# A change to a kernel

A Trainium2 kernel in Tile for eight cores. Each change is traced through the code before it is run; then its result is given, and at the end why.

## The inputs

From the reference program:

~~~python
kernel_name = 'mk_vit_tower_d1_tok_img1024_r4_5c4c7e'
~~~

The reference program's inputs, by name, type and shape, before any split over the cores:

~~~text
x: bfloat16 [64, 3, 224, 224]
L0_tok_W: bfloat16 [768, 256]
L0_attn_Wq_down: bfloat16 [256, 1024]
L0_attn_Wk_down: bfloat16 [256, 1024]
L0_attn_Wv_down: bfloat16 [256, 1024]
L0_attn_Wq_up_c: bfloat16 [64, 8]
L0_attn_Wq_up_e: bfloat16 [64, 8]
L0_attn_Wk_up_c: bfloat16 [64, 8]
L0_attn_Wk_up_e: bfloat16 [64, 8]
L0_attn_Wv_up: bfloat16 [64, 16]
L0_attn_Wc: bfloat16 [256, 256]
L0_ffn_w1: bfloat16 [1024, 256]
L0_ffn_b1: bfloat16 [1024]
L0_ffn_w2: bfloat16 [256, 1024]
L0_ffn_b2: bfloat16 [256]
~~~

## The kernel

This version passes the check below. Lines that stand in the diff are not repeated here, as marked.

~~~python
import numpy as np
import ml_dtypes
# ... lines 3 to 8 stand in the diff
AX = mybir.AxisListType
T = 196
NI = 8
PAIR = 2 * T
NG = NI // 2
# ... lines 14 to 19 stand in the diff
    bf = ml_dtypes.bfloat16
    ident = np.eye(128, dtype=np.float32)
    q = np.arange(128)[:, None]
    k = np.arange(128)[None, :]
    mask = np.where(k > q, -1e30, 0.0).astype(np.float32)
    mask4 = np.tile(mask, (1, 4))
    sel = np.zeros((128, 4, 128), np.float32)
    for g in range(4):
        for t in range(4):
            sel[32 * g + t, t, :] = -1.0
    gm = np.zeros((128, 128), np.float32)
    for g in range(4):
        b = 32 * g
        for d in range(8):
            gm[b + d, b + d] = 1.0
            for src in (8, 16):
                for dst in (8, 16):
                    gm[b + src + d, b + dst + d] = 1.0
    ones = np.full((128, 128), 1.0 / 256, np.float32)
    cen = np.zeros((128, 2, 256), np.float32)
    for c in range(2):
# ... lines 41 to 60 stand in the diff
        tc.tile_pool(name="const", bufs=1) as cp,
        tc.tile_pool(name="wk", bufs=2) as wk,
        tc.tile_pool(name="dram", bufs=1, space=bass.MemoryType.DRAM) as dp,
# ... lines 64 to 98 stand in the diff
            nc.gpsimd.memset(ut[:], 0.0)
            for hh in range(2):
                rows = slice(64 * hh, 64 * hh + 64)
                o = 32 * hh
                nc.gpsimd.dma_start(out=ut[rows, o : o + 8], in_=ins[f"L0_attn_W{n}_up_c"][:, :])
                nc.gpsimd.dma_start(out=ut[rows, o + 8 : o + 16], in_=ins[f"L0_attn_W{n}_up_e"][:, :])
                e = ut[rows, o + 8 : o + 16].rearrange("p (i two) -> p i two", two=2)
                r = ut[rows, o + 16 : o + 24].rearrange("p (i two) -> p i two", two=2)
                nc.gpsimd.tensor_scalar(r[:, :, 0], e[:, :, 1], -1.0, None, ALU.mult)
                nc.gpsimd.tensor_copy(r[:, :, 1], e[:, :, 0])
            u[n] = ut
        ut = cp.tile([128, 32], BF, name="uv")
        nc.gpsimd.memset(ut[:], 0.0)
# ... lines 112 to 117 stand in the diff
        nc.scalar.dma_start(out=w1n[:], in_=ins["L0_ffn_w1"].rearrange("(k p) d -> p k d", p=128))
        w2n = su.tile([128, 2, 1024], BF, name="w2n")
        nc.scalar.dma_start(out=w2n[:], in_=ins["L0_ffn_w2"].rearrange("(k p) h -> p k h", p=128))
        b1b = cp.tile([128, 8], BF, name="b1b")
        with nc.allow_non_contiguous_dma(reason="small bias"):
            nc.gpsimd.dma_start(out=b1b[:], in_=ins["L0_ffn_b1"].rearrange("(k p) -> p k", p=128))
        b1 = cp.tile([128, 8], F32, name="b1")
        nc.gpsimd.tensor_copy(b1[:], b1b[:])
        b2 = cp.tile([128, 256], BF, name="b2")
# ... lines 127 to 151 stand in the diff
        for n, width in (("q", 64), ("k", 64), ("v", 32)):
            wdt = su.tile([128, 8, 256], BF, name="wdt", bufs=2)
            for i in range(2):
# ... lines 155 to 162 stand in the diff
                    nc.tensor.matmul(
                        ps[:, j * width : (j + 1) * width],
                        wdt[:, j, i * 128 : (i + 1) * 128],
                        u[n][:],
                        start=True,
                        stop=True,
                    )
# ... lines 170 to 201 stand in the diff
                    nc.tensor.matmul(
                        ps[:, 0:n], cen[:, c, m * 128 : (m + 1) * 128], src(c), start=(c == 0), stop=(c == 1)
                    )
                nc.scalar.activation(sq[:, m, 0:n], ps[:, 0:n], ACTF.Square)
                hc.append(ps)
# ... lines 207 to 218 stand in the diff
                for f2 in range(2):
                    f = 2 * fp + f2
                    for a in range(4):
                        nc.tensor.transpose(
                            ps[:, f2, a * 98 : (a + 1) * 98],
# ... lines 224 to 231 stand in the diff
                    nc.tensor.matmul(
# ... lines 233 to 245 stand in the diff
                            ps[:, 0:PAIR], wf[n][:, c, t * 128 : (t + 1) * 128], zt[:, c, :], start=(c == 0), stop=(c == 1)
                        )
                    nc.vector.tensor_tensor(dst[:, t, :], ps[:, 0:PAIR], tab[:], op=ALU.mult)
# ... lines 249 to 435 stand in the diff
~~~

## The check

Each version is built for the chip and then run in the instruction-level simulator with its race detector on. The run must end, and the outputs must be finite and agree with the reference within bounds. A version can fail by a data race, a semaphore race, a deadlock, NaN or inf, wrong values, a read of memory that it has not written, or a refusal by the build. The simulator fills memory that was never written with NaN and refuses most reads of bytes that still belong to an earlier tile. Tile gives a tile its slot at its first write; tiles of one tag take their slots in the order in which the code first writes them, while other ready work may be reordered; a deadlock over slots is found when the kernel is built.

## Change 1, to the kernel above

~~~diff
--- before.py
+++ after.py
@@ -3,6 +3,7 @@
 import concourse.bass as bass
 from concourse import mybir
 BF = mybir.dt.bfloat16
+FH = mybir.dt.float16
 F32 = mybir.dt.float32
 ACTF = mybir.ActivationFunctionType
 ALU = mybir.AluOpType
@@ -14,6 +15,9 @@
 NTOK = NI * T
 TT = 112
 EPS = 1e-5
+SHIFT = 24.0
+L_HI = float(np.exp(80.0))
+L_LO = float(np.exp(-74.0))
 def input_shard_spec():
     return {"x": (("core_a", "core_b", "hbm"), None, None, None)}
 def _constants():
@@ -41,20 +45,21 @@
         for p in range(128):
             cen[p, c, :] = -1.0 / 256
             cen[p, c, c * 128 + p] += 1.0
-    bfc = np.concatenate(
-        [ident, mask4, sel.reshape(128, -1), gm, ones, cen.reshape(128, -1)], axis=1
-    ).astype(bf)
+    bfc = np.concatenate([ident, mask4, ones, cen.reshape(128, -1)], axis=1).astype(bf)
+    neg = np.full((128, 128), -0.5, np.float32)
+    fhc = np.concatenate([sel.reshape(128, -1), gm, neg, ident], axis=1).astype(np.float16)
     inv = 1.0 / 10000.0 ** (np.arange(0, 8, 2, dtype=np.float32) / 8)
     fr = np.arange(T, dtype=np.float32)[:, None] * inv[None, :]
     emb = np.concatenate([fr, fr], axis=-1).T
     slot = np.concatenate([np.ones((8, T)), np.cos(emb), np.sin(emb), np.zeros((8, T))], axis=0)
     tab = np.tile(np.tile(slot, (4, 1)), (1, 2)).astype(np.float32)
-    return bfc, tab
+    return bfc, fhc, tab
 def kernel(tc, ins, outs):
     nc = tc.nc
     out = outs[0]
     x = ins["x"]
-    bfc_np, tab_np = _constants()
+    bfc_np, fhc_np, tab_np = _constants()
+    fhc_d = nc.inline_tensor(fhc_np, name="fhc")
     bfc_d = nc.inline_tensor(bfc_np, name="bfc")
     tab_d = nc.inline_tensor(tab_np, name="ropetab")
     with (
@@ -64,35 +69,40 @@
         tc.tile_pool(name="mm", bufs=4, space=bass.MemoryType.PSUM) as mm,
         tc.tile_pool(name="sps", bufs=2, space=bass.MemoryType.PSUM) as sps,
     ):
-        nc.scalar.preload_act_table_set("natural_log_exp_and_others")
         su_cm = tc.tile_pool(name="setup", bufs=1)
         su = su_cm.__enter__()
+        nc.scalar.preload_act_table_set("natural_log_exp_and_others")
         xs = []
-        for g in range(NG):
-            t = su.tile([96, 14, 224], BF, name="xs", bufs=3)
-            for bc in range(6):
-                b, c = 2 * g + bc // 3, bc % 3
+        def load_x(g):
+            t = su.tile([96, 14, 224], BF, name="xs", bufs=2)
+            for b in range(2):
                 nc.sync.dma_start(
-                    out=t[16 * bc : 16 * bc + 16],
-                    in_=x[b, c].rearrange("(py i) w -> i py w", i=16),
+                    out=t[48 * b : 48 * b + 48],
+                    in_=x[2 * g + b].rearrange("c (py i) w -> c i py w", i=16),
                 )
             xs.append(t)
+        load_x(0)
         bfc = cp.tile([128, bfc_np.shape[1]], BF, name="bfc")
         nc.scalar.dma_start(out=bfc[:], in_=bfc_d[:])
-        tab = cp.tile([128, PAIR], F32, name="tab")
-        nc.scalar.dma_start(out=tab[:], in_=tab_d[:])
         ident = bfc[:, 0:128]
         mask4 = bfc[:, 128:640]
-        sel = bfc[:, 640:1152].rearrange("p (t k) -> p t k", t=4)
-        gmat = bfc[:, 1152:1280]
-        ones = bfc[:, 1280:1408]
-        cen = bfc[:, 1408:1920].rearrange("p (c f) -> p c f", c=2)
-        wtok = cp.tile([128, 6, 256], BF, name="wtok")
-        nc.scalar.dma_start(out=wtok[:], in_=ins["L0_tok_W"].rearrange("(k p) h -> p k h", p=128))
+        ones = bfc[:, 640:768]
+        cen = bfc[:, 768:1280].rearrange("p (c f) -> p c f", c=2)
         wd = {}
         for n in "qkv":
             wd[n] = su.tile([128, 2, 1024], BF, name=f"wd{n}")
             nc.scalar.dma_start(out=wd[n][:], in_=ins[f"L0_attn_W{n}_down"].rearrange("(k p) h -> p k h", p=128))
+        load_x(1)
+        wtok = cp.tile([128, 6, 256], BF, name="wtok")
+        nc.scalar.dma_start(out=wtok[:], in_=ins["L0_tok_W"].rearrange("(k p) h -> p k h", p=128))
+        fhc = cp.tile([128, fhc_np.shape[1]], FH, name="fhc")
+        nc.scalar.dma_start(out=fhc[:], in_=fhc_d[:])
+        sel = fhc[:, 0:512].rearrange("p (t k) -> p t k", t=4)
+        gmat = fhc[:, 512:640]
+        neg = fhc[:, 640:768]
+        identh = fhc[:, 768:896]
+        tab = cp.tile([128, PAIR], F32, name="tab")
+        nc.scalar.dma_start(out=tab[:], in_=tab_d[:])
         u = {}
         for n in "qk":
             ut = cp.tile([128, 64], BF, name=f"u{n}")
@@ -112,6 +122,8 @@
         for hh in range(2):
             nc.gpsimd.dma_start(out=ut[64 * hh : 64 * hh + 64, 16 * hh : 16 * hh + 16], in_=ins["L0_attn_Wv_up"][:, :])
         u["v"] = ut
+        load_x(2)
+        load_x(3)
         wc = cp.tile([128, 2, 256], BF, name="wc")
         nc.scalar.dma_start(out=wc[:], in_=ins["L0_attn_Wc"].rearrange("(k p) h -> p k h", p=128))
         w1n = su.tile([128, 8, 256], BF, name="w1n")
@@ -127,25 +139,31 @@
         nc.gpsimd.dma_start(out=b2[:], in_=ins["L0_ffn_b2"].rearrange("(o d) -> o d", o=1).to_broadcast([128, 256]))
         eps = cp.tile([128, 1], F32, name="eps")
         nc.gpsimd.memset(eps[:], EPS)
-        vaug = [cp.tile([128, 2, 16, 17], BF, name=f"vaug{i}") for i in range(2)]
-        mrep = [cp.tile([128, 2, 4, 32], BF, name=f"mrep{i}") for i in range(2)]
-        for i in range(2):
-            nc.gpsimd.memset(vaug[i][:], 1.0)
-            nc.gpsimd.memset(mrep[i][:], 0.0)
+        nshift = cp.tile([128, 1], F32, name="nshift")
+        nc.gpsimd.memset(nshift[:], -SHIFT)
+        onec = cp.tile([128, 1], F32, name="onec")
+        nc.gpsimd.memset(onec[:], 1.0)
+        vaug = [cp.tile([128, 2, 16, 17], BF, name=f"vaug{i}") for i in range(NI)]
+        for i in range(NI):
+            nc.gpsimd.memset(vaug[i][:, :, :, 16], 1.0)
+        rcall = cp.tile([128, NG, 2, 2, 16], F32, name="rcall")
+        nc.gpsimd.memset(rcall[:], 1.0)
+        qas = [cp.tile([128, 4, PAIR], FH, name=f"qa{g}") for g in range(NG)]
+        kas = [cp.tile([128, 4, PAIR], FH, name=f"ka{g}") for g in range(NG)]
+        hts = [cp.tile([128, 2, PAIR], BF, name=f"ht{g}") for g in range(NG)]
         h1t = cp.tile([128, 2, NTOK], BF, name="h1t")
         z2t = cp.tile([128, 2, NTOK], BF, name="z2t")
-        hsc = dp.tile([NG, 96, 3136], BF, name="scr")
+        hsc = [dp.tile([96, 3136], BF, name=f"scr{g}") for g in range(NG)]
         xtok = []
         for g in range(NG):
             xp = su.tile([96, 3136], BF, name="xp", bufs=2)
-            nc.vector.tensor_copy(
-                xp[:].rearrange("p (j py px) -> p j py px", j=16, py=14),
-                xs[g][:].rearrange("p py (px j) -> p j py px", j=16),
-            )
-            nc.sync.dma_start(out=hsc[g], in_=xp[:])
-            t = su.tile([98, 4, 768], BF, name="xtok", bufs=3)
+            xpv = xp[:].rearrange("p (j py px) -> p j py px", j=16, py=14)
+            xsv = xs[g][:].rearrange("p py (px j) -> p j py px", j=16)
+            nc.vector.tensor_copy(xpv, xsv)
+            nc.sync.dma_start(out=hsc[g][:], in_=xp[:])
+            t = su.tile([98, 4, 768], BF, name="xtok", bufs=2)
             nc.sync.dma_start(
-                out=t[:], in_=hsc[g].rearrange("p f -> (p f)").rearrange("(a p f) -> p a f", a=4, f=768)
+                out=t[:], in_=hsc[g][:].rearrange("p f -> (p f)").rearrange("(a p f) -> p a f", a=4, f=768)
             )
             xtok.append(t)
         wf = {}
@@ -155,8 +173,8 @@
                 ps = mm.tile([128, 8, 128], BF, name="mmt", tag="mm")
                 for j in range(8):
                     nc.tensor.transpose(ps[:, j, :], wd[n][:, i, j * 128 : (j + 1) * 128], ident)
-                nc.scalar.copy(wdt[:, :, i * 128 : (i + 1) * 128], ps[:])
-            wf[n] = cp.tile([128, 2, 8 * width], BF, name=f"wf{n}")
+                (nc.scalar.copy if i else nc.vector.tensor_copy)(wdt[:, :, i * 128 : (i + 1) * 128], ps[:])
+            wf[n] = cp.tile([128, 2, 8 * width], FH, name=f"wf{n}")
             for i in range(2):
                 ps = mm.tile([128, 512], F32, name="mmt", tag="mm")
                 for j in range(8):
@@ -170,32 +188,33 @@
                 nc.scalar.activation(
                     wf[n][:, i, :], ps[:, 0 : 8 * width], ACTF.Copy, scale=0.25 if n == "q" else 1.0
                 )
-        alpha1 = cp.tile([128, 8], F32, name="alpha1")
-        nc.vector.tensor_reduce(alpha1[:], w1n[:], AX.X, ALU.add, apply_absolute_value=True)
-        nc.vector.tensor_scalar(alpha1[:], alpha1[:], 1.0 / 256, None, ALU.mult)
-        alpha2 = cp.tile([128, 2], F32, name="alpha2")
-        nc.vector.tensor_reduce(alpha2[:], w2n[:], AX.X, ALU.add, apply_absolute_value=True)
-        nc.vector.tensor_scalar(alpha2[:], alpha2[:], 1.0 / 1024, None, ALU.mult)
-        s1 = su.tile([128, 8, 256], BF, name="s1")
-        nc.scalar.activation(s1[:], w1n[:], ACTF.Sign)
-        s2 = su.tile([128, 2, 1024], BF, name="s2")
-        nc.scalar.activation(s2[:], w2n[:], ACTF.Sign)
-        for i in range(2):
-            nc.gpsimd.tensor_scalar(s2[:, i, :], s2[:, i, :], alpha2[:, i : i + 1], None, ALU.mult)
         w1t = cp.tile([128, 2, 1024], BF, name="w1t")
         w2t = cp.tile([128, 8, 256], BF, name="w2t")
-        for i in range(2):
-            ps = mm.tile([128, 8, 128], BF, name="mmt", tag="mm")
-            for j in range(8):
-                nc.tensor.transpose(ps[:, j, :], s1[:, j, i * 128 : (i + 1) * 128], ident)
-            nc.scalar.copy(w1t[:, i, :], ps[:].rearrange("p j f -> p (j f)"))
-            ps = mm.tile([128, 8, 128], BF, name="mmt", tag="mm")
-            for j in range(8):
-                nc.tensor.transpose(ps[:, j, :], s2[:, i, j * 128 : (j + 1) * 128], ident)
-            nc.scalar.copy(w2t[:, :, i * 128 : (i + 1) * 128], ps[:])
+        alpha1 = cp.tile([128, 8], F32, name="alpha1")
+        alpha2 = cp.tile([128, 2], F32, name="alpha2")
+        def binarize():
+            nc.vector.tensor_reduce(alpha1[:], w1n[:], AX.X, ALU.add, apply_absolute_value=True)
+            nc.vector.tensor_scalar(alpha1[:], alpha1[:], 1.0 / 256, None, ALU.mult)
+            nc.vector.tensor_reduce(alpha2[:], w2n[:], AX.X, ALU.add, apply_absolute_value=True)
+            nc.vector.tensor_scalar(alpha2[:], alpha2[:], 1.0 / 1024, None, ALU.mult)
+            s1 = su.tile([128, 8, 256], BF, name="s1")
+            nc.scalar.activation(s1[:], w1n[:], ACTF.Sign)
+            s2 = su.tile([128, 2, 1024], BF, name="s2")
+            nc.scalar.activation(s2[:], w2n[:], ACTF.Sign)
+            for i in range(2):
+                nc.gpsimd.tensor_scalar(s2[:, i, :], s2[:, i, :], alpha2[:, i : i + 1], None, ALU.mult)
+            for i in range(2):
+                ps = mm.tile([128, 8, 128], BF, name="mmt", tag="mm")
+                for j in range(8):
+                    nc.tensor.transpose(ps[:, j, :], s1[:, j, i * 128 : (i + 1) * 128], ident)
+                nc.vector.tensor_copy(w1t[:, i, :], ps[:].rearrange("p j f -> p (j f)"))
+                ps = mm.tile([128, 8, 128], BF, name="mmt", tag="mm")
+                for j in range(8):
+                    nc.tensor.transpose(ps[:, j, :], s2[:, i, j * 128 : (j + 1) * 128], ident)
+                nc.vector.tensor_copy(w2t[:, :, i * 128 : (i + 1) * 128], ps[:])
         def layernorm(src, n, zdst):
             hc = []
-            sq = wk.tile([128, 2, 448], BF, name="sq", bufs=2)
+            sq = wk.tile([128, 2, PAIR], BF, name="sq", bufs=2)
             for m in range(2):
                 ps = mm.tile([128, 512], F32, name="mmt", tag="mm")
                 for c in range(2):
@@ -207,12 +226,14 @@
             var = mm.tile([128, 512], F32, name="mmt", tag="mm")
             for m in range(2):
                 nc.tensor.matmul(var[:, 0:n], ones, sq[:, m, 0:n], start=(m == 0), stop=(m == 1))
-            rstd = wk.tile([128, 448], F32, name="rstd", bufs=2)
+            rstd = wk.tile([128, PAIR], F32, name="rstd", bufs=2)
             nc.scalar.activation(rstd[:, 0:n], var[:, 0:n], ACTF.Ln, bias=eps[:])
             nc.scalar.activation(rstd[:, 0:n], rstd[:, 0:n], ACTF.Exp, scale=-0.5)
             for m in range(2):
                 nc.vector.tensor_tensor(zdst[:, m, 0:n], hc[m][:, 0:n], rstd[:, 0:n], op=ALU.mult)
-        for g in range(NG):
+        prods = {}
+        def front(g):
+            qa, ka, ht = qas[g], kas[g], hts[g]
             xt = wk.tile([128, 6, PAIR], BF, name="xt", bufs=2)
             for fp in range(3):
                 ps = mm.tile([128, 2, PAIR], BF, name="mmt", tag="mm")
@@ -224,8 +245,7 @@
                             xtok[g][:, a, f * 128 : (f + 1) * 128],
                             ident[0:98, 0:98],
                         )
-                nc.scalar.copy(xt[:, 2 * fp : 2 * fp + 2, :], ps[:])
-            ht = wk.tile([128, 2, PAIR], BF, name="ht", bufs=2)
+                nc.vector.tensor_copy(xt[:, 2 * fp : 2 * fp + 2, :], ps[:])
             for m in range(2):
                 ps = mm.tile([128, 512], F32, name="mmt", tag="mm")
                 for f in range(6):
@@ -233,13 +253,12 @@
                         ps[:, 0:PAIR], wtok[:, f, m * 128 : (m + 1) * 128], xt[:, f, :], start=(f == 0), stop=(f == 5)
                     )
                 nc.scalar.copy(ht[:, m, :], ps[:, 0:PAIR])
-            zt = wk.tile([128, 2, PAIR], BF, name="zt", bufs=2)
+            zt = wk.tile([128, 2, PAIR], FH, name="zt", bufs=2)
             layernorm(lambda c: ht[:, c, :], PAIR, zt)
-            qa = wk.tile([128, 4, PAIR], BF, name="qa", bufs=2)
-            kt = wk.tile([128, 4, PAIR], BF, name="kt", bufs=2)
-            ka = wk.tile([128, 4, PAIR], BF, name="ka", bufs=2)
+            kt = wk.tile([128, 4, PAIR], FH, name="kt", bufs=2)
+            pr = wk.tile([128, 4, PAIR], FH, name="pr", bufs=2)
             for t in range(4):
-                for n, dst in (("q", qa), ("k", kt)):
+                for n, dst in (("k", kt), ("q", qa)):
                     ps = mm.tile([128, 512], F32, name="mmt", tag="mm")
                     for c in range(2):
                         nc.tensor.matmul(
@@ -249,187 +268,215 @@
                 ps = mm.tile([128, 512], F32, name="mmt", tag="mm")
                 nc.tensor.matmul(ps[:, 0:PAIR], gmat, kt[:, t, :], start=True, stop=True)
                 nc.scalar.copy(ka[:, t, :], ps[:, 0:PAIR])
-            yt = wk.tile([128, 2, PAIR], BF, name="yt", bufs=2)
+                tmp = wk.tile([128, PAIR], FH, name="tmp", bufs=2)
+                nc.vector.scalar_tensor_tensor(tmp[:], qa[:, t, :], 1.6, ka[:, t, :], op0=ALU.mult, op1=ALU.add)
+                nc.vector.tensor_tensor(pr[:, t, :], tmp[:], qa[:, t, :], op=ALU.mult)
             for im in range(2):
+                va = vaug[2 * g + im]
                 o = im * T
-                va, mr = vaug[im], mrep[im]
                 ps = mm.tile([128, 2, 256], F32, name="mmt", tag="mm")
                 for kk, (k0, kn) in enumerate(((0, 128), (128, 68))):
                     for c in range(2):
                         nc.tensor.matmul(
                             ps[0:kn, kk, :], zt[:, c, o + k0 : o + k0 + kn], wf["v"][:, c, :], start=(c == 0), stop=(c == 1)
                         )
-                    nc.scalar.copy(
-                        va[0:kn, kk, :, 0:16], ps[0:kn, kk, :].rearrange("p (h d) -> p h d", h=16)
-                    )
-                for gp in range(2):
+                    nc.scalar.copy(va[0:kn, kk, :, 0:16], ps[0:kn, kk, :].rearrange("p (h d) -> p h d", h=16))
+            prods[g] = pr
+        def row_max(g, im):
+            qa, ka, o = qas[g], kas[g], im * T
+            mr = wk.tile([128, 2, 4, 32], FH, name="mr", bufs=1)
+            nc.gpsimd.memset(mr[:], 0.0)
+            for gp in range(2):
+                s = sps.tile([128, 2, 512], F32, name="s", tag="s")
+                for a in range(2):
+                    nc.tensor.matmul(s[:, a, :], ident, mask4, start=True, stop=False, skip_group_check=True)
+                for t in range(4):
+                    for a in range(2):
+                        r = slice(32 * (2 * gp + a), 32 * (2 * gp + a) + 32)
+                        nc.tensor.matmul(
+                            s[:, a, t * 128 : (t + 1) * 128], qa[r, t, o : o + 128], ka[r, t, o : o + 128],
+                            start=False, stop=True, skip_group_check=True,
+                        )
+                nc.vector.reduce_max(
+                    mr[:, 0, 2 * gp : 2 * gp + 2, 0:4], s[:].rearrange("p a (t k) -> p a t k", t=4), axis=AX.X
+                )
+                for tp in range(2):
                     s = sps.tile([128, 2, 512], F32, name="s", tag="s")
-                    for a in range(2):
-                        nc.tensor.matmul(s[:, a, :], ident, mask4, start=True, stop=False, skip_group_check=True)
-                    for t in range(4):
+                    for t2 in range(2):
+                        t = 2 * tp + t2
                         for a in range(2):
                             r = slice(32 * (2 * gp + a), 32 * (2 * gp + a) + 32)
                             nc.tensor.matmul(
-                                s[:, a, t * 128 : (t + 1) * 128],
-                                qa[r, t, o : o + 128],
-                                ka[r, t, o : o + 128],
-                                start=False,
-                                stop=True,
-                                skip_group_check=True,
+                                s[0:68, a, t2 * T : (t2 + 1) * T], qa[r, t, o + 128 : o + T], ka[r, t, o : o + T],
+                                start=(t2 == 0), stop=False, skip_group_check=True,
                             )
+                    for a in range(2):
+                        nc.tensor.matmul(
+                            s[0:68, a, 0 : 2 * T].rearrange("p (t k) -> p t k", t=2)[:, :, 128:T],
+                            ident[0:68, 0:68],
+                            mask4[0:68].rearrange("p (t k) -> p t k", t=4)[:, 0:2, 0:68],
+                            start=False, stop=True, skip_group_check=True,
+                        )
                     nc.vector.reduce_max(
-                        mr[:, 0, 2 * gp : 2 * gp + 2, 0:4], s[:].rearrange("p a (t k) -> p a t k", t=4), axis=AX.X
-                    )
-                for gp in range(2):
-                    for tp in range(2):
-                        s = sps.tile([128, 2, 512], F32, name="s", tag="s")
-                        for t2 in range(2):
-                            t = 2 * tp + t2
-                            for a in range(2):
-                                r = slice(32 * (2 * gp + a), 32 * (2 * gp + a) + 32)
-                                nc.tensor.matmul(
-                                    s[0:68, a, t2 * T : (t2 + 1) * T],
-                                    qa[r, t, o + 128 : o + T],
-                                    ka[r, t, o : o + T],
-                                    start=(t2 == 0),
-                                    stop=False,
-                                    skip_group_check=True,
-                                )
-                        for a in range(2):
-                            nc.tensor.matmul(
-                                s[0:68, a, 0 : 2 * T].rearrange("p (t k) -> p t k", t=2)[:, :, 128:T],
-                                ident[0:68, 0:68],
-                                mask4[0:68].rearrange("p (t k) -> p t k", t=4)[:, 0:2, 0:68],
-                                start=False,
-                                stop=True,
-                                skip_group_check=True,
-                            )
-                        nc.vector.reduce_max(
-                            mr[0:68, 1, 2 * gp : 2 * gp + 2, 2 * tp : 2 * tp + 2],
-                            s[0:68, :, 0 : 2 * T].rearrange("p a (t k) -> p a t k", t=2),
-                            axis=AX.X,
-                        )
-                mt = wk.tile([128, T], BF, name="mt", bufs=2)
-                ps = mm.tile([128, 1024], BF, name="mmt", tag="mm")
-                nc.tensor.transpose(ps[:, 0:128], mr[:, 0].rearrange("p g t -> p (g t)"), ident)
-                nc.tensor.transpose(ps[:, 128:T], mr[0:68, 1].rearrange("p g t -> p (g t)"), ident[0:68, 0:68])
-                nc.vector.tensor_copy(mt[:], ps[:, 0:T])
-                p0 = wk.tile([128, 2, 2, 2, 2, T], BF, name="p0", bufs=2)
-                p1 = wk.tile([128, 2, 2, 4, 68], BF, name="p1", bufs=2)
-                for gp in range(2):
-                    for tp in range(2):
-                        s = sps.tile([128, 2, 512], F32, name="s", tag="s")
-                        for t2 in range(2):
-                            t = 2 * tp + t2
-                            for a in range(2):
-                                r = slice(32 * (2 * gp + a), 32 * (2 * gp + a) + 32)
-                                dst = s[:, a, t2 * T : (t2 + 1) * T]
-                                nc.tensor.matmul(dst, ka[r, t, o : o + 128], qa[r, t, o : o + T], start=True, stop=False, skip_group_check=True)
-                            for a in range(2):
-                                r = slice(32 * (2 * gp + a), 32 * (2 * gp + a) + 32)
-                                dst = s[:, a, t2 * T : (t2 + 1) * T]
-                                nc.tensor.matmul(dst, sel[r, t, :], mt[r, :], start=False, stop=True, skip_group_check=True)
-                        pv = p0[:, gp, tp]
-                        nc.scalar.activation(
-                            pv, s[:, :, 0 : 2 * T].rearrange("p a (t k) -> p a t k", t=2), ACTF.Exp
-                        )
-                        pm = pv.rearrange("p a t k -> p (a t) k")[:, :, 0:128]
-                        nc.gpsimd.affine_select(
-                            pm, pm, pattern=[[0, 4], [1, 128]], compare_op=ALU.is_ge, fill=0.0, base=0, channel_multiplier=-1
-                        )
-                    s = sps.tile([128, 2, 512], F32, name="s", tag="s")
-                    for t in range(4):
-                        for a in range(2):
-                            r = slice(32 * (2 * gp + a), 32 * (2 * gp + a) + 32)
-                            dst = s[0:68, a, t * 68 : (t + 1) * 68]
-                            nc.tensor.matmul(dst, ka[r, t, o + 128 : o + T], qa[r, t, o + 128 : o + T], start=True, stop=False, skip_group_check=True)
-                        for a in range(2):
-                            r = slice(32 * (2 * gp + a), 32 * (2 * gp + a) + 32)
-                            dst = s[0:68, a, t * 68 : (t + 1) * 68]
-                            nc.tensor.matmul(dst, sel[r, t, 0:68], mt[r, 128:T], start=False, stop=True, skip_group_check=True)
-                    pv = p1[0:68, gp]
-                    nc.scalar.activation(
-                        pv, s[0:68, :, 0 : 4 * 68].rearrange("p a (t k) -> p a t k", t=4), ACTF.Exp
-                    )
-                    pm = pv.rearrange("p a t k -> p (a t) k")
-                    nc.gpsimd.affine_select(
-                        pm, pm, pattern=[[0, 8], [1, 68]], compare_op=ALU.is_ge, fill=0.0, base=0, channel_multiplier=-1
-                    )
-                yb = wk.tile([128, 2, 256], BF, name="yb", bufs=2)
-                for qt, (q0, qn) in enumerate(((0, 128), (128, 68))):
-                    ps = mm.tile([128, 512], F32, name="mmt", tag="mm")
-                    yv = ps[:, 0:272].rearrange("p (h d) -> p h d", d=17)
-                    for h in range(16):
-                        t, gr = h // 4, h % 4
-                        pk0 = p0[:, gr // 2, t // 2, gr % 2, t % 2, q0 : q0 + qn]
-                        nc.tensor.matmul(yv[0:qn, h, :], pk0, va[:, 0, h, :], start=True, stop=(qt == 0), skip_group_check=True)
-                        if qt == 1:
-                            nc.tensor.matmul(
-                                yv[0:qn, h, :], p1[0:68, gr // 2, gr % 2, t, :], va[0:68, 1, h, :], start=False, stop=True, skip_group_check=True
-                            )
-                    rc = wk.tile([128, 16], F32, name="rc", bufs=4)
-                    nc.vector.reciprocal(rc[0:qn], yv[0:qn, :, 16])
-                    nc.vector.tensor_tensor(
-                        yb[0:qn, qt, :].rearrange("p (h d) -> p h d", h=16),
-                        yv[0:qn, :, 0:16],
-                        rc[0:qn].unsqueeze(2).to_broadcast([qn, 16, 16]),
-                        op=ALU.mult,
-                    )
-                ps = mm.tile([128, 2, 512], BF, name="mmt", tag="mm")
-                for c in range(2):
-                    nc.tensor.transpose(ps[:, c, 0:128], yb[:, 0, c * 128 : (c + 1) * 128], ident)
-                    nc.tensor.transpose(ps[:, c, 128:T], yb[0:68, 1, c * 128 : (c + 1) * 128], ident[0:68, 0:68])
-                nc.scalar.copy(yt[:, :, o : o + T], ps[:, :, 0:T])
+                        mr[0:68, 1, 2 * gp : 2 * gp + 2, 2 * tp : 2 * tp + 2],
+                        s[0:68, :, 0 : 2 * T].rearrange("p a (t k) -> p a t k", t=2),
+                        axis=AX.X,
+                    )
+            mt = wk.tile([128, T], FH, name="mt", bufs=1)
+            ps = mm.tile([128, 1024], FH, name="mmt", tag="mm")
+            nc.tensor.transpose(ps[:, 0:128], mr[:, 0].rearrange("p g t -> p (g t)"), identh)
+            nc.tensor.transpose(ps[:, 128:T], mr[0:68, 1].rearrange("p g t -> p (g t)"), identh[0:68, 0:68])
+            nc.vector.tensor_copy(mt[:], ps[:, 0:T])
+            return mt
+        def attend(g, im, yt, exact):
+            qa, ka, va, o = qas[g], kas[g], vaug[2 * g + im], im * T
+            if exact:
+                mt = row_max(g, im)
+                def shift(r, t, kn, q0):
+                    return sel[r, t, 0:kn], mt[r, q0:T]
+            else:
+                pr = prods[g]
+                def shift(r, t, kn, q0):
+                    return neg[r, 0:kn], pr[r, t, o + q0 : o + T]
+            bias = {} if exact else {"bias": nshift[:]}
+            p0 = wk.tile([128, 2, 2, 2, 2, T], BF, name="p0", bufs=2)
+            p1 = wk.tile([128, 2, 2, 4, 68], BF, name="p1", bufs=2)
+            def scores(kn, k0, gp, ts, width, pv, n):
+                s = sps.tile([128, 2, 512], F32, name="s", tag="s")
+                for i, t in enumerate(ts):
+                    rs = [slice(32 * (2 * gp + a), 32 * (2 * gp + a) + 32) for a in range(2)]
+                    for a in range(2):
+                        nc.tensor.matmul(
+                            s[0:kn, a, i * width : (i + 1) * width], ka[rs[a], t, o + k0 : o + k0 + kn],
+                            qa[rs[a], t, o + k0 : o + T], start=(i == 0), stop=False, skip_group_check=True,
+                        )
+                    for a in range(2):
+                        w, m = shift(rs[a], t, kn, k0)
+                        nc.tensor.matmul(
+                            s[0:kn, a, i * width : (i + 1) * width], w, m, start=False, stop=True, skip_group_check=True
+                        )
+                kw = dict(bias)
+                if kw:
+                    kw["bias"] = nshift[0:kn]
+                nc.scalar.activation(
+                    pv, s[0:kn, :, 0 : len(ts) * width].rearrange("p a (t k) -> p a t k", t=len(ts)), ACTF.Exp, **kw
+                )
+                pm = pv.rearrange("p a t k -> p (a t) k")[:, :, 0:kn]
+                nc.gpsimd.affine_select(
+                    pm, pm, pattern=[[0, 2 * len(ts)], [1, kn]], compare_op=ALU.is_ge, fill=0.0, base=0,
+                    channel_multiplier=-1,
+                )
+            for gp in range(2):
+                for tp in range(2):
+                    scores(128, 0, gp, (2 * tp, 2 * tp + 1), T, p0[:, gp, tp], 4)
+                scores(68, 128, gp, (0, 1, 2, 3), 68, p1[0:68, gp], 8)
+            yb = wk.tile([128, 2, 256], BF, name="yb", bufs=2)
+            for qt, (q0, qn) in enumerate(((0, 128), (128, 68))):
+                ps = mm.tile([128, 512], F32, name="mmt", tag="mm")
+                yv = ps[:, 0:272].rearrange("p (h d) -> p h d", d=17)
+                for h in range(16):
+                    t, gr = h // 4, h % 4
+                    pk0 = p0[:, gr // 2, t // 2, gr % 2, t % 2, q0 : q0 + qn]
+                    nc.tensor.matmul(yv[0:qn, h, :], pk0, va[:, 0, h, :], start=True, stop=(qt == 0), skip_group_check=True)
+                    if qt == 1:
+                        nc.tensor.matmul(
+                            yv[0:qn, h, :], p1[0:68, gr // 2, gr % 2, t, :], va[0:68, 1, h, :], start=False, stop=True, skip_group_check=True
+                        )
+                rc = rcall[0:qn, g, im, qt, :]
+                nc.vector.reciprocal(rc, yv[0:qn, :, 16])
+                nc.vector.tensor_tensor(
+                    yb[0:qn, qt, :].rearrange("p (h d) -> p h d", h=16),
+                    yv[0:qn, :, 0:16],
+                    rc.unsqueeze(2).to_broadcast([qn, 16, 16]),
+                    op=ALU.mult,
+                )
+            ps = mm.tile([128, 2, 512], BF, name="mmt", tag="mm")
+            for c in range(2):
+                nc.tensor.transpose(ps[:, c, 0:128], yb[:, 0, c * 128 : (c + 1) * 128], ident)
+                nc.tensor.transpose(ps[:, c, 128:T], yb[0:68, 1, c * 128 : (c + 1) * 128], ident[0:68, 0:68])
+            nc.scalar.copy(yt[:, :, o : o + T], ps[:, :, 0:T])
+        def post(g, yt):
+            gs = slice(g * PAIR, (g + 1) * PAIR)
             for m in range(2):
                 ps = mm.tile([128, 512], F32, name="mmt", tag="mm")
                 for c in range(2):
                     nc.tensor.matmul(
                         ps[:, 0:PAIR], wc[:, c, m * 128 : (m + 1) * 128], yt[:, c, :], start=(c == 0), stop=(c == 1)
                     )
-                nc.vector.tensor_tensor(h1t[:, m, g * PAIR : (g + 1) * PAIR], ps[:, 0:PAIR], ht[:, m, :], op=ALU.add)
-            gs = slice(g * PAIR, (g + 1) * PAIR)
+                nc.vector.tensor_tensor(h1t[:, m, gs], ps[:, 0:PAIR], hts[g][:, m, :], op=ALU.add)
             layernorm(lambda c: h1t[:, c, gs], PAIR, z2t[:, :, gs])
+        front(0)
+        for g in range(NG):
+            yt = wk.tile([128, 2, PAIR], BF, name="yt", bufs=2)
+            attend(g, 0, yt, False)
+            if g + 1 < NG:
+                front(g + 1)
+            attend(g, 1, yt, False)
+            post(g, yt)
+            if g == 1:
+                binarize()
+        okt = wk.tile([128, NG * 64], F32, name="okt", bufs=1)
+        okl = wk.tile([128, NG * 64], F32, name="okl", bufs=1)
+        rcf = rcall[:].rearrange("p g i q h -> p (g i q h)")
+        nc.vector.tensor_scalar(okt[:], rcf, 1.0 / L_HI, None, ALU.is_ge)
+        nc.vector.tensor_scalar(okl[:], rcf, 1.0 / L_LO, None, ALU.is_le)
+        nc.vector.tensor_tensor(okt[:], okt[:], okl[:], op=ALU.mult)
+        okm = wk.tile([128, 1], F32, name="okm", bufs=1)
+        nc.vector.tensor_reduce(okm[:], okt[:], AX.X, ALU.min)
+        okp = mm.tile([128, 512], F32, name="mmt", tag="mm")
+        nc.tensor.matmul(okp[0:1, 0:1], onec[:], okm[:], start=True, stop=True)
+        oki = wk.tile([1, 1], mybir.dt.int32, name="oki", bufs=1)
+        nc.vector.tensor_copy(oki[:], okp[0:1, 0:1])
+        good = nc.values_load(oki[0:1, 0:1], min_val=0, max_val=128)
+        with tc.If(good < 128):
+            for g in range(NG):
+                yt = wk.tile([128, 2, PAIR], BF, name="yt", bufs=2)
+                for im in range(2):
+                    attend(g, im, yt, True)
+                post(g, yt)
         su_cm.__exit__(None, None, None)
         fp_cm = tc.tile_pool(name="ffn", bufs=1)
         fp = fp_cm.__enter__()
-        every = fp.tile([TT, 8, NTOK // TT, 256], BF, name="every")
-        mine = fp.tile([TT, NTOK // TT, 256], BF, name="mine")
+        NA = NTOK // TT
+        pieces = [(0, 4), (4, 8), (8, 12), (12, 14)]
+        every = [fp.tile([TT, 8, b - a, 256], BF, name=f"every{i}") for i, (a, b) in enumerate(pieces)]
+        mine = [fp.tile([TT, b - a, 256], BF, name=f"mine{i}") for i, (a, b) in enumerate(pieces)]
         ov = out.rearrange("b t d -> (b t) d").rearrange("(r a p) d -> p r a d", r=8, p=TT)
-        for f0 in range(0, NTOK, 448):
-            n = min(448, NTOK - f0)
-            gt = fp.tile([128, 8, 448], BF, name="gt", bufs=2)
-            for j in range(8):
-                ps = mm.tile([128, 512], F32, name="mmt", tag="mm")
-                for c in range(2):
-                    nc.tensor.matmul(
-                        ps[:, 0:n], w1t[:, c, j * 128 : (j + 1) * 128], z2t[:, c, f0 : f0 + n], start=(c == 0), stop=(c == 1)
-                    )
-                nc.scalar.activation(
-                    gt[:, j, 0:n], ps[:, 0:n], ACTF.Gelu, bias=b1[:, j : j + 1], scale=alpha1[:, j : j + 1]
-                )
-            for a in range(n // TT):
-                ps = mm.tile([128, 512], F32, name="mmt", tag="mm")
-                for c in range(2):
-                    nc.tensor.matmul(
-                        ps[0:TT, c * 128 : (c + 1) * 128],
-                        h1t[:, c, f0 + a * TT : f0 + (a + 1) * TT],
-                        ident,
-                        start=(c == 0),
-                        stop=False,
-                        skip_group_check=True,
-                    )
+        with tc.collective(
+            replica_groups=[list(range(8))], shared_outs=[e[:] for e in every], sems=len(pieces)
+        ) as cc:
+            for pi, (a0, a1) in enumerate(pieces):
+                f0, n = a0 * TT, (a1 - a0) * TT
+                gt = fp.tile([128, 8, 448], BF, name="gt", bufs=2)
                 for j in range(8):
-                    nc.tensor.matmul(
-                        ps[0:TT, 0:256], gt[:, j, a * TT : (a + 1) * TT], w2t[:, j, :], start=False, stop=(j == 7), skip_group_check=True
-                    )
-                nc.vector.tensor_tensor(mine[:, f0 // TT + a, :], ps[0:TT, 0:256], b2[0:TT, :], op=ALU.add)
-            a0, a1 = f0 // TT, (f0 + n) // TT
-            with tc.collective(replica_groups=[list(range(8))], shared_outs=[every[:]], sems=1) as cc:
-                (recv,) = cc.sems
+                    ps = mm.tile([128, 512], F32, name="mmt", tag="mm")
+                    for c in range(2):
+                        nc.tensor.matmul(
+                            ps[:, 0:n], w1t[:, c, j * 128 : (j + 1) * 128], z2t[:, c, f0 : f0 + n], start=(c == 0), stop=(c == 1)
+                        )
+                    nc.scalar.activation(
+                        gt[:, j, 0:n], ps[:, 0:n], ACTF.Gelu, bias=b1[:, j : j + 1], scale=alpha1[:, j : j + 1]
+                    )
+                for a in range(a1 - a0):
+                    ps = mm.tile([128, 512], F32, name="mmt", tag="mm")
+                    for c in range(2):
+                        nc.tensor.matmul(
+                            ps[0:TT, c * 128 : (c + 1) * 128],
+                            h1t[:, c, f0 + a * TT : f0 + (a + 1) * TT],
+                            ident,
+                            start=(c == 0),
+                            stop=False,
+                            skip_group_check=True,
+                        )
+                    for j in range(8):
+                        nc.tensor.matmul(
+                            ps[0:TT, 0:256], gt[:, j, a * TT : (a + 1) * TT], w2t[:, j, :], start=False, stop=(j == 7), skip_group_check=True
+                        )
+                    nc.vector.tensor_tensor(mine[pi][:, a, :], ps[0:TT, 0:256], b2[0:TT, :], op=ALU.add)
                 inc = cc.remote_dma_broadcast_einops(
-                    every[:, :, a0:a1, :], mine[:, a0:a1, :], remote_sem=recv, repeat="R p a f -> S p R a f"
-                )
-                cc.wait_inc(recv, inc, acquire=[every[:, :, a0:a1, :]])
-            for r in range(8):
-                (nc.sync if r % 2 else nc.scalar).dma_start(out=ov[:, r, a0:a1, :], in_=every[:, r, a0:a1, :])
+                    every[pi][:], mine[pi][:], remote_sem=cc.sems[pi], repeat="R p a f -> S p R a f"
+                )
+                cc.wait_inc(cc.sems[pi], inc, acquire=[every[pi][:]])
+                for r in range(2):
+                    nc.sync.dma_start(out=ov[:, 4 * r : 4 * r + 4, a0:a1, :], in_=every[pi][:, 4 * r : 4 * r + 4])
         fp_cm.__exit__(None, None, None)
~~~

### Trace

1. Hunks, in order.
- Names `FH`, `SHIFT`, `L_HI`, `L_LO` are added.
- Constants are split: `bfc` becomes 1280 columns BF, `fhc` 896 columns FH.
- `load_x` uses `xs` with 2 slots and one DMA per image instead of three. The weight loads move.
- `vaug` becomes 8 tiles. New `cp` tiles are `fhc`, `rcall`, 4 `qa`, 4 `ka`, 4 `ht`, `nshift`, `onec`. `hsc` becomes four DRAM tiles; `xtok` has 2 slots.
- `wf` becomes FH. `binarize` becomes a function, called at g == 1.
- `sq` and `rstd` shrink to 392 columns.
- `front`, `row_max`, `attend`, `post` replace the loop. The softmax shift is estimated, and a `tc.If` recomputes it exactly.
- The FFN uses four `every`, four `mine` and one collective with four semaphores.

2. Constants. `bfc` is 128 + 512 + 128 + 512 = 1280, and the slices 0:128, 128:640, 640:768, 768:1280 match. `fhc` is 512 + 128 + 128 + 128 = 896, sliced at 512, 640, 768. `identh` is the last block. Each is filled by a DMA under its own name before its first reader.

3. Does `load_x` with two slots lock up? `load_x(2)` comes before any copy that reads `xs[0]`. Its first write needs the release of `xs[0]`, which needs `nc.vector.tensor_copy(xpv, xsv)` at g = 0. That copy needs only `xp` slot 0 and the data of load 0, neither behind load 2. Tile may run it first, so no cycle forms. `xtok[2]` waits for the transposes of `front(0)`, which of the `xtok` tiles need `xtok[0]` alone. No lock here.

4. Are the operand shapes of that DMA right? Destination `t[48 * b : 48 * b + 48]` is [48, 14, 224]. Source `x[2 * g + b].rearrange("c (py i) w -> c i py w", i=16)` is [3, 16, 14, 224]. Both have 150528 elements and c, i in order give partition 16c + i, so the data order is right. The ranks differ, and c (step 50176) and i (step 224) cannot merge into one dim. Whether the builder splits the 48 on its own is not settled by any printed line; the Trainium skill does not say. It stays open.

5. PSUM. `mm` is 4 banks, `sps` 2 slots of 2 banks, 8 in all. `okp` uses tag mm. `layernorm` holds two `hc` and one `var`, 3 of 4.

6. Score groups: is `start=(i == 0)` sound? Bank a of `s` gets, at i = 0, a starting matmul in columns 0:196; its bits clear over the bank, then those columns set. The shift matmul adds there. At i = 1 columns 196:392 have clear bits, so the non-starting matmul overwrites and the shift adds. The page "PSUM — Partial Sum Buffer" states exactly this overwrite where a bit is clear. For kn = 68 the four blocks end at 272. Within a bank all four writers use row group 2gp + a, so different row tiles never meet in one bank.

7. The shift: `neg` holds -0.5 over 32 rows, `pr` holds qa·(1.6·qa + ka), so a query column receives -(0.8|q|² + 0.5 q·k), a per-query constant that softmax cancels. `nshift` adds -24. `pr` is made in `front(g)` and read by both `attend(g, ·)`; `front(g+1)` takes the second slot and `front(g+2)` comes after the last reader of `pr(g)`. All float16 operand pairs match: `ka`/`qa`, `neg`/`pr`, `gmat`/`kt`, `wf`/`zt`, `sel`/`mt`, `mr`/`identh`.

8. Does `rcall` expose unwritten bytes? It is memset to 1.0 whole; rows 68:128 of qt = 1 stay 1.0, inside [e^-80, e^74]. The minimum per partition is 0 or 1, the ones matmul sums 128, and `good < 128` selects the exact path. In that path `qas`, `kas`, `vaug`, `hts` for every g are still held, since each has its own tile.

9. `mr` is memset whole on GpSimd, then reduced into; rows 0:68 of half 1 are transposed. `yb[0:68, 1]` alone is read. `vaug` columns 16 are set by memset, 0:16 by copies for the rows read.

10. Space, since `cp` grew greatly. Bytes per partition, padded to 32. `cp`:
- bfc 2560, wtok 3072, fhc 1792, tab 1568, u 320, wc 1024, b1b and b1 64, b2 512, eps, nshift, onec 96: 11008.
- vaug 8 × 1088 = 8704; rcall 1024; qa and ka 8 × 3136 = 25088; hts 4 × 1568 = 6272; h1t and z2t 12544.
- wf 2048 + 2048 + 1024 = 5120; w1t and w2t 8192; alphas 64.
- Sum: 78016.

11. `wk`: sq 3136, rstd 3136, xt 9408, zt 3136, kt 6272, pr 6272, tmp 1600, mr 512, mt 416, p0 12544, p1 4352, yb 2048, yt 3136, okt and okl 2048, okm and oki 64. Sum 58080. Together with `cp`: 136096.

12. Setup phase: xs 12544, wd 12288, w1n and w2n 8192, xp 12544, xtok 12288, wdt 8192, s1 and s2 8192: 74240. Total 210336. The page "SBUF — State Buffer" gives 224 KiB active less 16 KiB of descriptor scratch, about 208 KiB, which is 212992. This phase fits with 2656 to spare.

13. FFN phase: `su` closes, `fp` opens, and `wk` and `cp` are still open by the `with`. every: 3 × 8·4·256·2 = 49152, plus 8192, gives 57344. mine: 3 × 2048 + 1024 = 7168. gt: 2 × 7168 = 14336. Sum 78848, which is 4608 more than `su`. Total 136096 + 78848 = 214944, over 212992 by 1952. Both pools that could give room back stay open until the outer `with` ends. The tiles of `qas`, `kas`, `vaug` sit in a pool with `bufs=1`, each with its own name, so none shares a slot.

14. Collective: piece pi waits on `cc.sems[pi]` alone, writes its own `every[pi]`, and the row ranges 0:4, 4:8, 8:12, 12:14 cover the 14. Two output DMAs per piece read ranks 0–3 and 4–7 after the acquire. No shared count remains between pieces.

15. Weighing: order, slots, accumulation and values close. The trace leaves two build-time places open: the FFN-phase sum, over the stated limit by 1952 bytes, and the DMA of unequal ranks. The limit is stated as approximate, which leaves some room for a pass. Were it to pass, the riskiest access would be the shared bank writes of step 6, closed by `start=(i == 0)`. The forecast is a refusal by the build for want of SBUF space.

Verdict before the run: the build refuses it (chance of passing: 35 in 100).

### Result

The version was refused by the build.

~~~text
ValueError: Not enough space for pool "ffn" with 77 kb per partition, max_allocated=0 in MemoryType.SB. There was 74.9375 kb per partition left
Pool allocated at kernel.py:478
~~~

## Trying a fix

Step 13 found this fault: pool "ffn" wants 77 kb, its 78848 bytes, and 74.9375 kb (76736 bytes) is left, so 2112 are missing. A repair can free that in an open pool; one `xt` slot in `wk` gives 4704 and leaves the FFN's buffers alone.

~~~diff
--- before.py
+++ after.py
@@ -235,5 +235,5 @@
         def front(g):
             qa, ka, ht = qas[g], kas[g], hts[g]
-            xt = wk.tile([128, 6, PAIR], BF, name="xt", bufs=2)
+            xt = wk.tile([128, 6, PAIR], BF, name="xt", bufs=1)
             for fp in range(3):
                 ps = mm.tile([128, 2, PAIR], BF, name="mmt", tag="mm")
~~~

With one slot of `xt`, 81440 bytes remain for the 78848 of "ffn", 2592 to spare, and the setup phase shrinks too. The copy into `xt` in `front(g+1)` waits only for the `wtok` matmuls of `front(g)`, which need nothing later, so no lock forms. Left are faults the refusal hid: the four-dimensional output DMAs, the `tc.If` arm and the collective with four semaphores. The space closes; these later parts keep the chance moderate. Chance of passing: 66 in 100.

The patched version was refused by the build.

~~~text
ValueError: Unable to balance aps with more than 3 dims for APs xs_112 and x with shapes [48, 14, 1, 224] and [3, 16, 14, 224]; aps [[3136, 48], [224, 14], [1, 1], [1, 224]] and [[50176, 3], [224, 16], [3584, 14], [1, 224]]
Generated at kernel.py:79
ant_traceback:   File "test.py", line 543, in test_kernel
_ret = kernel(tc, ins, outs)
File "kernel.py", line 84, in kernel
load_x(0)
File "kernel.py", line 79, in load_x
nc.sync.dma_start(
I-113:  SP DMACopy out=[sym_ap(xs_112)] in=[sym_ap(x)] queue=qSPDynamicHW mode=Copy oob_is_err=True cce_op=AluOpType.bypass single_packet=False ant_dge_precooked=False  update:S[DMAHW0_88]+=16 layer=timed_kernel
~~~

### A second try, on top of the first

The space fault is gone; the build now refuses what step 6's predecessor, step 4, left open, and the first refusal hid it. At `load_x(0)` the side `xs_112` has 48 partitions as one dim of step 3136. The side `x` has 3 channels of step 50176, 16 rows of step 224, 14 patch rows of step 3584 and 224 columns. Since 16 × 224 = 3584 is not 50176, `c` and `i` do not merge, and splitting the 48 to match gives four dims against a limit of 3. The change set this off by taking a whole image per DMA. A repair must supply three dims: one DMA per channel. The output DMAs have the same slip, likely refused too: `ov[:, 4 * r : 4 * r + 4, a0:a1, :]` spans 4 ranks of step 14 × TT × 256 that cannot merge with 2 or 4 blocks, so they go per rank.

~~~diff
--- before.py
+++ after.py
@@ -76,8 +76,9 @@
         def load_x(g):
             t = su.tile([96, 14, 224], BF, name="xs", bufs=2)
-            for b in range(2):
+            for bc in range(6):
+                b, c = 2 * g + bc // 3, bc % 3
                 nc.sync.dma_start(
-                    out=t[48 * b : 48 * b + 48],
-                    in_=x[2 * g + b].rearrange("c (py i) w -> c i py w", i=16),
+                    out=t[16 * bc : 16 * bc + 16],
+                    in_=x[b, c].rearrange("(py i) w -> i py w", i=16),
                 )
             xs.append(t)
@@ -478,5 +479,5 @@
                 )
                 cc.wait_inc(cc.sems[pi], inc, acquire=[every[pi][:]])
-                for r in range(2):
-                    nc.sync.dma_start(out=ov[:, 4 * r : 4 * r + 4, a0:a1, :], in_=every[pi][:, 4 * r : 4 * r + 4])
+                for r in range(8):
+                    nc.sync.dma_start(out=ov[:, r, a0:a1, :], in_=every[pi][:, r])
         fp_cm.__exit__(None, None, None)
~~~

Both sides of each load are now [16, 14, 224], and of each store [112, 4 or 2, 256], three dims as in the passing version. Partition 16·bc + i keeps the data order, and the six loads cover all 96 partitions. No space total moves. The trace of the kernel reached its end, so what remains is later: the `tc.If` arm, and the four semaphores under the race detector. That weighs for a pass, with doubt. Chance of passing: 72 in 100.

The patched version passed the check.

The run confirms that the patched version builds and passes; it was not run on a chip. Both refusals are cured. Given up are the second `xt` slot, with its possible overlap, one load per image and two stores per piece. The store hunk was never tested alone, and no message names the stores, so "have the same slip" is unproven. In "step 6's predecessor, step 4", the step meant is simply step 4. The first try's list of "faults the refusal hid" is wrong: the `tc.If` arm and the collective with four semaphores passed the check unchanged, and the list left out the load that step 4 had named and the build refused next.

## Why change 1 failed

The rule for space is that pools open together must fit the partition, which the first message enforces. What protected `ffn` before the change was a smaller `const`: the old `every`, `mine` and `gt` also came to 78848 bytes, so that pool did not grow. `const` went from two `vaug` tiles to eight, and took over `qas`, `kas` and `hts`, one tile per group, where `wk` had rotated two slots of each. Closing `su` returns none of that.

The rule for the load comes from the second message: the builder does not balance a pair of access patterns that needs more than three dims. Before the change each load took one channel, so partition row, patch row and column were the three dims.

On a chip. The build refuses this version, so no program exists and nothing reaches a chip.

The trace in hindsight. Right: step 13 decided the first refusal, resting on the sums of steps 10 and 11, and step 4's doubt proved to be a second fault, which the second run showed once the space was cured.

Step 13's "over 212992 by 1952" is right as a subtraction but understates the shortfall, 78848 − 76736 = 2112. Step 12's "2656 to spare" is off for the same reason: 76736 − 74240 = 2496. Both took the page's approximate limit as exact; with the trace's own 136096 for `cp` and `wk`, the builder allowed 212832. What takes the other 160 bytes is not shown.

Step 15 treated the unequal ranks as a lesser doubt beside the sum, yet it was enough for a refusal by itself. Step 6's "all four writers" is wrong for kn = 68: with four values of `t`, each bank takes eight matmuls, all of them in one row group, so its conclusion stands.

To carry over. When per-group tiles move from a rotating pool into one that stays open, add that pool, the work pool and each later pool in bytes for every phase, because a later pool that did not change can be the one that no longer fits. When several DMAs are merged into one, count the dims that cannot merge on either side.
